# Attention scores recast as per-head-pair products over mixed high/low operands (q_mix, k_mix), with the GpSimd placement and its semaphores reworked

A Trainium2 kernel in raw Bass, reviewed for correctness before it was run.

## The reference

~~~python
import numpy as np
import jax
import jax.numpy as jnp
def _softmax(x, axis=-1):
    return jax.nn.softmax(x, axis=axis)
def _gelu(x):
    return jax.nn.gelu(x, approximate=True)
def _silu(x):
    return jax.nn.silu(x)
def _sigmoid(x):
    return jax.nn.sigmoid(x)
def _layernorm(x, axis=-1, eps=1e-05):
    m = jnp.mean(x, axis=axis, keepdims=True)
    v = jnp.var(x, axis=axis, keepdims=True)
    return (x - m) / jnp.sqrt(v + eps)
def _scatter_add(tgt, idx, src, axis=0):
    return tgt.at[idx].add(src)
def _segment_sum(src, seg, n):
    return jax.ops.segment_sum(src, seg, n)
kernel_name = 'mk_adj_resnorm_d1_adj_r2_5a28fe'
def setup_inputs(seed: int=0):
    np.random.seed(seed)
    _w = jnp.asarray
    def _rec_inputs():
        import jax
        import jax.numpy as jnp
        _gk = jax.random.key(seed)
        x = 7.22e-05 + 1 * jax.random.normal(jax.random.fold_in(_gk, 1), (128, 128, 512), jnp.float32)
        _a = jax.random.bernoulli(jax.random.fold_in(_gk, 2), 0.125, (128, 128, 128))
        _a = jnp.logical_or(_a, jnp.swapaxes(_a, -1, -2))
        _a = jnp.logical_or(_a, jnp.eye(128, dtype=bool))
        _af = _a.astype(jnp.float32)
        _af = _af * jax.random.uniform(jax.random.fold_in(_gk, 3), (128, 128, 128), jnp.float32, 0.05, 4.42607)
        adj = _af
        return (x, adj)
    x, adj = _rec_inputs()
    def _L0_gnn_setup():
        import jax, jax.numpy as jnp
        import numpy as np
        NUM_HEADS = 16
        key = jax.random.key(seed)
        ks = jax.random.split(key, 7)
        B, N, D = (16, 256, 512)
        return {'x': jax.random.normal(ks[0], (B, N, D), dtype=jnp.float32), 'spatial_encoding': jax.random.normal(ks[1], (B, N, N), dtype=jnp.float32), 'edge_encoding': jax.random.normal(ks[2], (B, N, N), dtype=jnp.float32), 'Wq': jax.random.normal(ks[3], (D, D), dtype=jnp.float32) * D ** (-0.5), 'Wk': jax.random.normal(ks[4], (D, D), dtype=jnp.float32) * D ** (-0.5), 'Wv': jax.random.normal(ks[5], (D, D), dtype=jnp.float32) * D ** (-0.5), 'Wo': jax.random.normal(ks[6], (D, D), dtype=jnp.float32) * D ** (-0.5)}
    _L0_gnn_all = _L0_gnn_setup()
    _L0_gnn_in = {k: v for k, v in _L0_gnn_all.items() if k in ('Wq', 'Wk', 'Wv', 'Wo')}
    del _L0_gnn_all
    return {'x': x, 'adj': adj, 'L0_gnn_Wq': _L0_gnn_in['Wq'], 'L0_gnn_Wk': _L0_gnn_in['Wk'], 'L0_gnn_Wv': _L0_gnn_in['Wv'], 'L0_gnn_Wo': _L0_gnn_in['Wo']}
def reference(x, adj, L0_gnn_Wq, L0_gnn_Wk, L0_gnn_Wv, L0_gnn_Wo):
    import jax
    import jax.numpy as jnp
    def _L0_gnn_ref(x, spatial_encoding, edge_encoding, Wq, Wk, Wv, Wo):
        import jax, jax.numpy as jnp
        import numpy as np
        NUM_HEADS = 16
        B, N, D = x.shape
        H = NUM_HEADS
        hd = D // H
        scale = D ** (-0.5)
        def split_heads(t):
            return t.reshape(B, N, H, hd).transpose(0, 2, 1, 3)
        q = split_heads(x @ Wq.T)
        k = split_heads(x @ Wk.T)
        v = split_heads(x @ Wv.T)
        bias = (spatial_encoding + edge_encoding)[:, None]
        a = jnp.einsum('bhnd,bhmd->bhnm', q, k) * scale + bias
        row_nonzero = jnp.any(a != 0, axis=-1, keepdims=True)
        a = jnp.where(row_nonzero, a, -jnp.inf)
        p = jax.nn.softmax(a, axis=-1)
        p = jnp.where(jnp.isnan(p), 0.0, p)
        o = jnp.einsum('bhnm,bhmd->bhnd', p, v)
        o = o.transpose(0, 2, 1, 3).reshape(B, N, D)
        return o @ Wo.T
    x = _layernorm(x + _L0_gnn_ref(x, adj, adj, L0_gnn_Wq, L0_gnn_Wk, L0_gnn_Wv, L0_gnn_Wo), axis=-1)
    return x
_drawn_inputs = setup_inputs
def setup_inputs(seed=0):
    import zlib
    import numpy as np
    out = dict(_drawn_inputs(seed))
    spreads = {}
    factors = {}
    for name, (base, spread) in spreads.items():
        noise = np.random.default_rng([zlib.crc32(name.encode()), seed]).standard_normal(out[name].shape)
        drawn = base * np.exp(spread * noise) if base else spread * noise
        out[name] = jnp.asarray(drawn.astype(out[name].dtype))
    for name, factor in factors.items():
        out[name] = (out[name] * factor).astype(out[name].dtype)
    return out
~~~

## The kernel before

This version passed the check below.

~~~python
from contextlib import ExitStack
import concourse.bass as bass
from concourse import mybir
F32 = mybir.dt.float32
F32R = mybir.dt.float32r
ALU = mybir.AluOpType
ACT = mybir.ActivationFunctionType
AX = mybir.AxisListType
P = 128
GRAPHS = 128
NODES = 128
D = 512
HEADS = 16
HD = D // HEADS
CH = D // P
TILES = CH
TH = HEADS // TILES
GG = 4
GROUPS = GRAPHS // GG
SPG = TILES * GG
PAIR = 2
STEPS = PAIR * SPG
ITERS = GROUPS // PAIR
SCALE = float(D) ** -0.5
EPS = 1e-5
BIG = 3.0e38
INF = float("inf")
PLAN = [("q", 1, 0), ("v", 0, 1), ("v", 1, 1), ("k", 2, 0),
        ("q", 2, 0), ("o", 0, -1), ("o", 1, -1), ("k", 3, 0),
        ("q", 3, 0), ("o", 2, -1), ("o", 3, -1), ("k", 0, 1),
        ("q", 0, 1), ("v", 2, 1), ("v", 3, 1), ("k", 1, 1)]
FIRST = [("k", 0), ("q", 0), ("v", 0), ("v", 1), ("v", 2), ("v", 3), ("k", 1)]
ORDER = "kqvo"
WEIGHT = {"q": 0, "k": 1, "v": 2, "o": 3}
SPLIT_STEPS = (9, 10, 13, 14)
ADJ_AT = 13
LN_LAG = 6
DRAIN = 10 + LN_LAG + 1
class Step:
    def __init__(self, m, r):
        self.m, self.r = m, r
        self.r16 = r % SPG
        self.par = (r // SPG) % PAIR
        self.t = self.r16 // GG
        self.i = r % GG
    def times(self, per, const):
        return self.m * per + const
    def _count(self, per, const, most):
        n = self.m * per + const
        if isinstance(self.m, int) and not 0 < n <= most:
            return None
        return n
    def quad(self, lag):
        return self._count(STEPS, self.r - lag + 1, GROUPS * SPG)
    def phase(self, lag):
        return self._count(PAIR * TILES, self.r // GG - lag + 1, GROUPS * TILES)
    def group(self, ahead):
        return self._count(PAIR, self.r // SPG + ahead + 1, GROUPS)
    def product(self, lag):
        r = self.r - lag
        kind, index, ahead = PLAN[r % SPG]
        g = r // SPG + ahead
        n = self._count(PAIR * GG, GG * g + index + 1, GRAPHS)
        return None if n is None else (kind, index, g % PAIR, n)
def o_slot(tile, par):
    return tile if tile or not par else TILES
def build(nc, xt_d, x_d, adj_d, wq_d, wk_d, wv_d, wo_d, out_d):
    ctx = ExitStack()
    with ctx:
        def sb(name, shape, dt=F32):
            return ctx.enter_context(nc.sbuf_tensor(name, shape, dt))
        def bank(name):
            return ctx.enter_context(nc.psum_tensor(name, [P, 512], F32))
        def sem(name):
            return ctx.enter_context(nc.semaphore(name))
        w_hi = sb("w_hi", [P, 4, CH, D], F32R)
        w_lo = sb("w_lo", [P, 4, CH, D], F32R)
        xt_raw = sb("xt_raw", [P, 2, 512])
        xt_hi = sb("xt_hi", [P, PAIR, CH, 512], F32R)
        xt_lo = sb("xt_lo", [P, PAIR, CH, 512], F32R)
        q_hi = sb("q_hi", [P, 2, 512], F32R)
        q_lo = sb("q_lo", [P, 2, 512], F32R)
        k_hi = sb("k_hi", [P, 512], F32R)
        k_lo = sb("k_lo", [P, 512], F32R)
        kd_hi = sb("kd_hi", [P, 2, GG, TH * NODES], F32R)
        kd_lo = sb("kd_lo", [P, 2, GG, TH * NODES], F32R)
        v_sb = sb("v_sb", [P, PAIR, GG, D])
        x_sb = sb("x_sb", [P, GG, D])
        adj_sb = sb("adj_sb", [P, PAIR, GG, NODES])
        neg_a = sb("neg_a", [P, 2, TH, NODES])
        e_sb = sb("e_sb", [P, 2, TH, NODES])
        e_t = sb("e_t", [P, 2, TH, NODES])
        o_hi = sb("o_hi", [P, TILES + 1, 512], F32R)
        o_lo = sb("o_lo", [P, TILES + 1, 512], F32R)
        ident = sb("ident", [P, P])
        constants = sb("constants", [P, 5])
        ones, eps, minus_half, one_and_half, minus_one = (constants[:, c:c + 1] for c in range(5))
        neg_max = sb("neg_max", [P, 2, TH])
        neg_min = sb("neg_min", [P, 2, TH])
        sums = sb("sums", [P, 2, TH])
        recip = sb("recip", [P, 2, TH])
        abs_max = sb("abs_max", [P, 2, TH])
        nonzero = sb("nonzero", [P, 2, TH])
        r_inv = sb("r_inv", [P, 2, TH])
        ln_stats = sb("ln_stats", [P, 6])
        mean_var = sb("mean_var", [P, GG, 2])
        ln_tmp = sb("ln_tmp", [P, 7])
        rstd = sb("rstd", [P, GG])
        shift = sb("shift", [P, GG])
        ps_w = [bank("ps_w0"), bank("ps_w1")]
        ps_s = [bank("ps_s0"), bank("ps_s1")]
        ps_t = [bank("ps_t0"), bank("ps_t1")]
        ps_o = [bank("ps_o0"), bank("ps_o1")]
        consts = sem("consts")
        CONSTS = 7
        zeroed = sem("zeroed")
        w_loaded = {(kind, c): sem(f"w{kind}_loaded{c}") for kind in ORDER for c in range(CH)}
        w_hi_done = sem("w_hi_done")
        w_lo_done = sem("w_lo_done")
        xt_staged = {(g, c): sem(f"xt_staged{g}{c}") for g in range(PAIR) for c in range(CH)}
        xt_loaded = [sem(f"xt_loaded{n}") for n in range(2)]
        x_loaded = sem("x_loaded")
        adj_loaded = [sem(f"adj_loaded{n}") for n in range(PAIR)]
        adj_done = sem("adj_done")
        xt_hi_done = sem("xt_hi_done")
        xt_lo_done = sem("xt_lo_done")
        made = {kind: sem(f"{kind}_made") for kind in "qkvo"}
        v_copied = sem("v_copied")
        q_hi_done = sem("q_hi_done")
        q_lo_done = sem("q_lo_done")
        k_hi_done = sem("k_hi_done")
        k_lo_done = sem("k_lo_done")
        kd_done = sem("kd_done")
        scores_done = sem("scores_done")
        biased = sem("biased")
        min_done = sem("min_done")
        exp_done = sem("exp_done")
        turned = sem("turned")
        turned_copied = sem("turned_copied")
        values_done = sem("values_done")
        abs_done = sem("abs_done")
        nonzero_done = sem("nonzero_done")
        recip_done = sem("recip_done")
        r_done = sem("r_done")
        normalised = sem("normalised")
        o_hi_done = sem("o_hi_done")
        o_lo_done = sem("o_lo_done")
        added = sem("added")
        stats_done = sem("stats_done")
        mean_done = sem("mean_done")
        pool_step = sem("pool_step")
        rstd_done = sem("rstd_done")
        normed = sem("normed")
        stored = sem("stored")
        def iterations(eng, step):
            for r in range(STEPS):
                step(Step(0, r))
            with eng.Fori(1, ITERS - 1) as m:
                for r in range(STEPS):
                    step(Step(m, r))
            for r in range(STEPS + DRAIN):
                step(Step(ITERS - 1, r))
        w_stage = {"k": v_sb[:, 1], "q": x_sb[:, :, :], "v": v_sb[:, 0], "o": v_sb[:, 1]}
        xt_stage = {(g, c): buffer[:, c % 2].rearrange("p a b -> p (a b)")
                    for g, c, buffer in ((0, 0, neg_a), (0, 1, neg_a), (0, 2, e_sb), (0, 3, e_sb), (1, 0, e_t), (1, 1, e_t))}
        xt_stage[1, 2] = xt_raw[:, 0, :]
        xt_stage[1, 3] = xt_raw[:, 1, :]
        block = ctx.enter_context(nc.Block())
        @block.sync
        def _(sp):
            def stage_w(kind, c):
                sp.dma_start(w_stage[kind][:, c], {"q": wq_d, "k": wk_d, "v": wv_d, "o": wo_d}[kind][:, c]
                             ).then_inc(w_loaded[kind, c], 16)
            def stage_chunk(g, c):
                sp.dma_start(xt_stage[g, c], xt_d[g, c]).then_inc(xt_staged[g, c], 16)
            for c in range(CH):
                stage_chunk(0, c)
                stage_w("k", c)
            for c in range(CH):
                stage_w("q", c)
            for c in range(CH):
                stage_w("v", c)
            sp.dma_start(adj_sb[:, 0], adj_d[0]).then_inc(adj_loaded[0], 16)
            for c in range(CH):
                stage_chunk(1, c)
            for c in range(CH):
                if c == 0:
                    sp.wait_ge(w_hi_done, CH)
                    sp.wait_ge(w_lo_done, CH)
                stage_w("o", c)
            def step(s):
                g = s.r // SPG
                for c in range(CH):
                    if s.r16 == (0 if c < 2 else SPLIT_STEPS[c - 2] + 2) and (n := s.group(2)) is not None:
                        before = s.times(PAIR * CH, CH * (g + 2) + c - 1)
                        sp.wait_ge(xt_hi_done, before)
                        sp.wait_ge(xt_lo_done, before)
                        sp.dma_start(xt_raw[:, c % 2, :], xt_d[n - 1, c]).then_inc(xt_loaded[c % 2], 16)
                if s.r16 == 0 and (n := s.group(1)) is not None:
                    if (n1 := s.quad(1)) is not None:
                        sp.wait_ge(biased, n1)
                    sp.dma_start(adj_sb[:, 1 - s.par], adj_d[n - 1]).then_inc(adj_loaded[1 - s.par], 16)
                if (p := s.product(LN_LAG)) is not None and p[0] == "o":
                    sp.wait_ge(normed, p[3])
                    sp.dma_start(out_d[s.times(PAIR, (s.r - LN_LAG) // SPG - 1), :, p[1], :],
                                 x_sb[:, p[1], :]).then_inc(stored, 16)
                if s.r16 == 1 and (n := s.group(-1)) is not None:
                    if s.group(-2) is not None:
                        sp.wait_ge(stored, s.times(16 * GG * PAIR, 16 * GG * (g - 1)))
                    sp.dma_start(x_sb[:, :, :], x_d[n - 1]).then_inc(x_loaded, 16)
            sp.wait_ge(w_hi_done, 2 * CH)
            sp.wait_ge(w_lo_done, 2 * CH)
            iterations(sp, step)
            sp.wait_ge(stored, 16 * GRAPHS)
        @block.gpsimd
        def _(pool):
            pool.memset(ident[:, :], 0.0).then_inc(consts, 1)
            pool.memset(ones, 1.0).then_inc(consts, 1)
            pool.memset(eps, EPS).then_inc(consts, 1)
            pool.memset(minus_half, -0.5).then_inc(consts, 1)
            pool.memset(one_and_half, 1.5).then_inc(consts, 1)
            pool.memset(minus_one, -1.0).then_inc(consts, 1)
            pool.memset(kd_hi[:, :, :, :].bitcast(F32), 0.0).then_inc(zeroed, 1)
            pool.wait_ge(consts, 6)
            pool.affine_select(out=ident[:, :], in_=ident[:, :], compare_op=ALU.not_equal, fill=1.0,
                               base=0, pattern=[[-1, P]], channel_multiplier=1).then_inc(consts, 1)
            def spread(slot):
                for dense, diagonal in ((k_hi, kd_hi), (k_lo, kd_lo)):
                    for h in range(TH):
                        rows = slice(HD * h, HD * (h + 1))
                        out = diagonal[rows, slot, :, h * NODES:(h + 1) * NODES]
                        block = dense[rows, :].bitcast(F32).rearrange("p (g n) -> p g n", g=GG)
                        if dense is k_hi and h == 0:
                            pool.tensor_tensor(out, block, constants[rows, 0:1].unsqueeze(2).to_broadcast([HD, GG, NODES]),
                                               ALU.mult)
                        else:
                            last = pool.tensor_scalar(out, block, 1.0, 0.0, ALU.mult, ALU.add)
                last.then_inc(kd_done, 1)
            pool.wait_ge(zeroed, 2)
            pool.wait_ge(consts, CONSTS)
            pool.wait_ge(k_hi_done, 1)
            pool.wait_ge(k_lo_done, 1)
            spread(0)
            def latest(s, kind, lag):
                for more in range(lag, lag + 2 * SPG):
                    if (p := s.product(more)) is not None and p[0] == kind:
                        return p[3]
            def step(s):
                g = s.r // SPG
                def min_count(const):
                    n = s.times(PAIR * CH, const)
                    return min(n, CH * GROUPS) if isinstance(n, int) else n
                if s.r16 - 1 in SPLIT_STEPS and s.group(2) is not None:
                    c = SPLIT_STEPS.index(s.r16 - 1)
                    n = s.times(PAIR * CH, CH * (g + 2) + c + 1)
                    pool.wait_ge(kd_done, latest(s, "k", 2))
                    pool.wait_ge(xt_hi_done, n)
                    pool.tensor_tensor(xt_lo[:, s.par, c, :], xt_raw[:, c % 2, :],
                                       xt_hi[:, s.par, c, :].bitcast(F32), ALU.subtract).then_inc(xt_lo_done, 1)
                if (p := s.product(1)) is not None and p[0] == "k":
                    pool.wait_ge(k_hi_done, p[3])
                    pool.wait_ge(k_lo_done, p[3])
                    if (n1 := s.quad(1)) is not None:
                        pool.wait_ge(scores_done, n1)
                    pool.wait_ge(xt_lo_done, min_count(CH * (g + 2) + sum(step + 1 <= s.r16 for step in SPLIT_STEPS)))
                    if (n1 := latest(s, "o", 4)) is not None:
                        pool.wait_ge(rstd_done, n1)
                    spread(p[1] % 2)
                if (p := s.product(3)) is not None and p[0] == "o":
                    i = p[1]
                    ve, minus_mean, y, vy, vyy, half, rest = (ln_tmp[:, c:c + 1] for c in range(7))
                    before = GG * ((s.r - 3) // SPG - 1) + i
                    def own(c):
                        pool.wait_ge(pool_step, s.times(8 * PAIR * GG, 8 * before + c))
                    pool.wait_ge(kd_done, latest(s, "k", 1))
                    if not (isinstance(p[3], int) and p[3] == 1):
                        pool.wait_ge(rstd_done, p[3] - 1)
                    pool.wait_ge(mean_done, p[3])
                    pool.tensor_tensor(ve, mean_var[:, i, 1:2], eps, ALU.add).then_inc(pool_step, 1)
                    pool.tensor_tensor(minus_mean, mean_var[:, i, 0:1], minus_one, ALU.mult).then_inc(pool_step, 1)
                    own(1)
                    pool.tensor_tensor(y, ve, minus_half, ALU.pow).then_inc(pool_step, 1)
                    own(3)
                    pool.tensor_tensor(vy, ve, y, ALU.mult).then_inc(pool_step, 1)
                    own(4)
                    pool.tensor_tensor(vyy, vy, y, ALU.mult).then_inc(pool_step, 1)
                    own(5)
                    pool.tensor_tensor(half, vyy, minus_half, ALU.mult).then_inc(pool_step, 1)
                    own(6)
                    pool.tensor_tensor(rest, half, one_and_half, ALU.add).then_inc(pool_step, 1)
                    own(7)
                    pool.tensor_tensor(rstd[:, i:i + 1], y, rest, ALU.mult).then_inc(pool_step, 1)
                    own(8)
                    pool.tensor_tensor(shift[:, i:i + 1], minus_mean, rstd[:, i:i + 1], ALU.mult).then_inc(rstd_done, 1)
            iterations(pool, step)
        @block.tensor
        def _(pe):
            def split_product(out, chunks, lhs_hi, lhs_lo, rhs_hi, rhs_lo, before=None):
                for c in range(chunks):
                    if before:
                        before(c)
                    pe.matmul(out, lhs_lo(c), rhs_hi(c), start=(c == 0), stop=False)
                    pe.matmul(out, lhs_hi(c), rhs_lo(c), start=False, stop=False)
                for c in range(chunks):
                    last = pe.matmul(out, lhs_hi(c), rhs_hi(c), start=False, stop=(c == chunks - 1))
                return last
            def weight_product(kind, index, par, out, before=None):
                w, cols = WEIGHT[kind], slice(index * P, (index + 1) * P)
                if kind in "qk":
                    last = split_product(out, CH, lambda c: w_hi[:, w, c, cols], lambda c: w_lo[:, w, c, cols],
                                         lambda c: xt_hi[:, par, c, :], lambda c: xt_lo[:, par, c, :], before)
                elif kind == "v":
                    last = split_product(out, CH, lambda c: xt_hi[:, par, c, cols], lambda c: xt_lo[:, par, c, cols],
                                         lambda c: w_hi[:, w, c, :], lambda c: w_lo[:, w, c, :], before)
                else:
                    last = split_product(out, CH, lambda c: o_hi[:, o_slot(c, par), cols],
                                         lambda c: o_lo[:, o_slot(c, par), cols],
                                         lambda c: w_hi[:, w, c, :], lambda c: w_lo[:, w, c, :], before)
                last.then_inc(made[kind], 1)
            released = {"v": v_copied, "k": k_lo_done, "q": q_lo_done, "o": added}
            for u, (kind, index) in enumerate(FIRST):
                def before(c):
                    n = CH * ORDER.index(kind) + c + 1
                    if kind == "k":
                        pe.wait_ge(xt_hi_done, c + 1)
                        pe.wait_ge(xt_lo_done, c + 1)
                    pe.wait_ge(w_hi_done, n)
                    pe.wait_ge(w_lo_done, n)
                if u >= 2:
                    k2, i2 = FIRST[u - 2]
                    pe.wait_ge(released[k2], i2 + 1)
                weight_product(kind, index, 0, ps_w[(u + 1) % 2][:, :], before if index == 0 else None)
            pe.wait_ge(consts, CONSTS)
            def step(s):
                b = s.r % 2
                if s.quad(0) is not None:
                    if s.i == 0:
                        pe.wait_ge(kd_done, s.phase(0))
                        pe.wait_ge(q_lo_done, s.phase(0))
                    if (n := s.quad(2)) is not None:
                        pe.wait_ge(biased, n)
                    slot, nodes = s.t % 2, slice(s.i * NODES, (s.i + 1) * NODES)
                    split_product(ps_s[b][:, :], 1, lambda c: q_hi[:, slot, nodes], lambda c: q_lo[:, slot, nodes],
                                  lambda c: kd_hi[:, slot, s.i, :], lambda c: kd_lo[:, slot, s.i, :]
                                  ).then_inc(scores_done, 1)
                if (n := s.quad(2)) is not None:
                    if (n4 := s.quad(4)) is not None:
                        pe.wait_ge(turned_copied, n4)
                    pe.wait_ge(normalised, n)
                    for h in range(TH):
                        last = pe.transpose(ps_t[b][:, h * P:(h + 1) * P], e_sb[:, b, h, :], ident[:, :])
                    last.then_inc(turned, 1)
                if (p := s.product(0)) is not None:
                    kind, index, par, n = p
                    for lag in range(2, SPG, 2):
                        if (p2 := s.product(lag)) is not None:
                            pe.wait_ge(released[p2[0]], p2[3])
                            break
                    if kind == "v" and index == 0:
                        pe.wait_ge(xt_hi_done, s.times(PAIR * CH, CH * (s.r // SPG + 2)))
                        pe.wait_ge(xt_lo_done, s.times(PAIR * CH, CH * (s.r // SPG + 2)))
                    if kind == "o" and index == 0:
                        if not isinstance(s.m, int) or s.m == 0:
                            pe.wait_ge(w_hi_done, 4 * CH)
                            pe.wait_ge(w_lo_done, 4 * CH)
                        pe.wait_ge(o_hi_done, s.times(PAIR * TILES, TILES * (s.r // SPG)))
                        pe.wait_ge(o_lo_done, s.times(PAIR * TILES, TILES * (s.r // SPG)))
                    weight_product(kind, index, par, ps_w[b][:, :])
                if (n := s.quad(2)) is not None:
                    r2 = s.r - 2
                    par, t, i = (r2 // SPG) % PAIR, (r2 % SPG) // GG, r2 % GG
                    if r2 % SPG < GG:
                        pe.wait_ge(v_copied, s.times(PAIR * GG, GG * (r2 // SPG) + i + 1))
                    if i == 0 and (n1 := s.phase(2)) is not None:
                        pe.wait_ge(o_lo_done, n1)
                    pe.wait_ge(turned_copied, n)
                    for h in range(TH):
                        cols = slice((TH * t + h) * HD, (TH * t + h + 1) * HD)
                        last = pe.matmul(ps_o[(r2 // GG) % 2][HD * h:HD * (h + 1), i * P:(i + 1) * P], v_sb[:, par, i, cols],
                                         e_t[:, b, h, :], start=True, stop=True)
                    last.then_inc(values_done, 1)
            iterations(pe, step)
        @block.scalar
        def _(act):
            def copy(out, in_, scale=1.0):
                return act.activation(out, in_, ACT.Copy, scale=scale)
            def take(kind, index, par, n, in_, later):
                act.wait_ge(made[kind], n)
                if kind == "v":
                    copy(v_sb[:, par, index, :], in_).then_inc(v_copied, 1)
                elif kind == "q":
                    copy(q_hi[:, index % 2, :], in_, SCALE).then_inc(q_hi_done, 1)
                elif kind == "k":
                    if later:
                        act.wait_ge(kd_done, n - 1)
                    copy(k_hi[:, :], in_).then_inc(k_hi_done, 1)
            def weight_hi(kind, c):
                act.wait_ge(w_loaded[kind, c], 16)
                copy(w_hi[:, WEIGHT[kind], c, :], w_stage[kind][:, c]).then_inc(w_hi_done, 1)
            def staged_hi(g, c):
                act.wait_ge(xt_staged[g, c], 16)
                copy(xt_hi[:, g, c, :], xt_stage[g, c]).then_inc(xt_hi_done, 1)
            def first(u):
                kind, index = FIRST[u]
                take(kind, index, 0, index + 1, ps_w[(u + 1) % 2][:, :], False)
            for c in range(CH):
                staged_hi(0, c)
                weight_hi("k", c)
            for c in range(CH):
                weight_hi("q", c)
            first(0)
            for c in range(CH):
                weight_hi("v", c)
            first(1)
            first(2)
            for c in range(CH):
                staged_hi(1, c)
            first(3)
            for c in range(CH):
                weight_hi("o", c)
            first(4)
            first(5)
            def step(s):
                b = s.r % 2
                if (p := s.product(1)) is not None and p[0] != "o":
                    kind, index, par, n = p
                    if isinstance(s.m, int) and s.m == 0 and (kind, par, index) == ("v", 1, 0):
                        act.wait_ge(w_lo_done, 4 * CH)
                    take(kind, index, par, n, ps_w[1 - b][:, :], True)
                if (n := s.quad(2)) is not None:
                    if (n4 := s.quad(4)) is not None:
                        act.wait_ge(values_done, n4)
                    act.wait_ge(turned, n)
                    copy(e_t[:, b].rearrange("p a b -> p (a b)"), ps_t[b][:, :]).then_inc(turned_copied, 1)
                if (n := s.quad(0)) is not None:
                    if (n2 := s.quad(2)) is not None:
                        act.wait_ge(turned, n2)
                    act.wait_ge(biased, n)
                    for h in range(TH):
                        last = act.activation(e_sb[:, b, h, :], neg_a[:, b, h, :], ACT.Exp, scale=-1.0,
                                              bias=neg_max[:, b, h:h + 1],
                                              accum_out=sums[:, b, h:h + 1])
                    last.then_inc(exp_done, 1)
                if s.r16 in SPLIT_STEPS and s.group(2) is not None:
                    c = SPLIT_STEPS.index(s.r16)
                    g = s.r // SPG
                    if c == 0:
                        act.wait_ge(made["q"], s.times(PAIR * TILES, TILES * (g + 1)))
                    act.wait_ge(xt_loaded[c % 2], s.times(16 * PAIR * 2, 16 * (2 * g + c // 2 + 1)))
                    copy(xt_hi[:, s.par, c, :], xt_raw[:, c % 2, :]).then_inc(xt_hi_done, 1)
                if s.i == 2 and (n := s.phase(1)) is not None:
                    f = s.r // GG - 1
                    g, t = f // TILES, f % TILES
                    free = s._count(PAIR * GG, GG * (g if t else g - 1), GRAPHS)
                    if free is not None:
                        act.wait_ge(made["o"], free)
                    act.wait_ge(values_done, s.quad(3))
                    copy(o_hi[:, o_slot(t, g % PAIR), :], ps_o[f % 2][:, :]).then_inc(o_hi_done, 1)
                if (p := s.product(LN_LAG)) is not None and p[0] == "o":
                    act.wait_ge(rstd_done, p[3])
                    row = x_sb[:, p[1], :]
                    act.activation(row, row, ACT.Identity, scale=rstd[:, p[1]:p[1] + 1],
                                   bias=shift[:, p[1]:p[1] + 1]).then_inc(normed, 1)
            iterations(act, step)
        @block.vector
        def _(dve):
            def rest(out, whole, hi):
                return dve.tensor_tensor(out, whole, hi.bitcast(F32), ALU.subtract)
            def x_lo(par, c, n, whole):
                dve.wait_ge(xt_hi_done, n)
                rest(xt_lo[:, par, c, :], whole, xt_hi[:, par, c, :]).then_inc(xt_lo_done, 1)
            def double_adj(par):
                adj = adj_sb[:, par].rearrange("p a b -> p (a b)")
                dve.tensor_scalar(adj, adj, 2.0, None, ALU.mult).then_inc(adj_done, 1)
            def take_lo(kind, index, n, in_, later):
                if kind == "q":
                    dve.wait_ge(q_hi_done, n)
                    dve.scalar_tensor_tensor(out=q_lo[:, index % 2, :], in0=in_, scalar=SCALE,
                                             in1=q_hi[:, index % 2, :].bitcast(F32), op0=ALU.mult,
                                             op1=ALU.subtract).then_inc(q_lo_done, 1)
                elif kind == "k":
                    if later:
                        dve.wait_ge(kd_done, n - 1)
                    dve.wait_ge(k_hi_done, n)
                    rest(k_lo[:, :], in_, k_hi[:, :]).then_inc(k_lo_done, 1)
            def weight_lo(kind, c):
                dve.wait_ge(w_hi_done, CH * ORDER.index(kind) + c + 1)
                w = WEIGHT[kind]
                rest(w_lo[:, w, c, :], w_stage[kind][:, c], w_hi[:, w, c, :]).then_inc(w_lo_done, 1)
            dve.memset(kd_lo[:, :, :, :].bitcast(F32), 0.0).then_inc(zeroed, 1)
            for c in range(CH):
                x_lo(0, c, c + 1, xt_stage[0, c])
                weight_lo("k", c)
            for c in range(CH):
                weight_lo("q", c)
            take_lo("k", 0, 1, ps_w[1][:, :], False)
            for c in range(CH):
                weight_lo("v", c)
            take_lo("q", 0, 1, ps_w[0][:, :], False)
            for c in range(CH):
                x_lo(1, c, CH + c + 1, xt_stage[1, c])
            for c in range(CH):
                weight_lo("o", c)
            dve.wait_ge(adj_loaded[0], 16)
            double_adj(0)
            def step(s):
                b = s.r % 2
                g = s.r // SPG
                if s.i == 3 and (n := s.phase(1)) is not None:
                    f = s.r // GG - 1
                    slot = o_slot(f % TILES, (f // TILES) % PAIR)
                    dve.wait_ge(o_hi_done, n)
                    rest(o_lo[:, slot, :], ps_o[f % 2][:, :], o_hi[:, slot, :]).then_inc(o_lo_done, 1)
                if (n := s.quad(0)) is not None:
                    dve.wait_ge(scores_done, n)
                    if s.r16 == 0:
                        dve.wait_ge(adj_done, s.group(0))
                    if (n2 := s.quad(2)) is not None:
                        dve.wait_ge(exp_done, n2)
                aggr = (p := s.product(3)) is not None and p[0] == "o"
                if aggr:
                    dve.wait_ge(stats_done, p[3])
                a = 1 - b
                def bias(h):
                    return dve.tensor_tensor_reduce(
                        out=neg_a[:, b, h, :], in0=ps_s[b][:, h * NODES:(h + 1) * NODES],
                        in1=adj_sb[:, s.par, s.i, :], scale=-1.0, scalar=INF, op0=ALU.add, op1=ALU.min,
                        accum_out=neg_max[:, b, h:h + 1])
                if (n := s.quad(1)) is not None:
                    n3 = s.quad(3)
                    if n3 is not None:
                        dve.wait_ge(abs_done, n3)
                    dve.wait_ge(biased, n)
                    dve.tensor_reduce(neg_min[:, a], neg_a[:, a], AX.X, ALU.max).then_inc(min_done, 1)
                    if n3 is not None:
                        dve.wait_ge(r_done, n3)
                    dve.wait_ge(exp_done, n)
                    dve.reciprocal(recip[:, a], sums[:, a]).then_inc(recip_done, 1)
                if s.quad(0) is not None:
                    bias(0)
                if aggr:
                    dve.bn_aggr(mean_var[:, p[1], :], ln_stats[:, :]).then_inc(mean_done, 1)
                if (n := s.quad(1)) is not None:
                    if n3 is not None:
                        dve.wait_ge(nonzero_done, n3)
                    dve.wait_ge(min_done, n)
                    dve.scalar_tensor_tensor(out=abs_max[:, a], in0=neg_max[:, a], scalar=-1.0, in1=neg_min[:, a],
                                             op0=ALU.mult, op1=ALU.max).then_inc(abs_done, 1)
                if s.quad(0) is not None:
                    bias(1)
                if (n := s.quad(1)) is not None:
                    dve.wait_ge(abs_done, n)
                    dve.tensor_scalar(nonzero[:, a], abs_max[:, a], 0.0, None, ALU.is_gt).then_inc(nonzero_done, 1)
                if s.quad(0) is not None:
                    bias(2)
                if (n := s.quad(1)) is not None:
                    if n3 is not None:
                        dve.wait_ge(normalised, n3)
                    dve.wait_ge(nonzero_done, n)
                    dve.wait_ge(recip_done, n)
                    dve.scalar_tensor_tensor(out=r_inv[:, a], in0=recip[:, a], scalar=0.0, in1=nonzero[:, a],
                                             op0=ALU.max, op1=ALU.mult).then_inc(r_done, 1)
                if s.quad(0) is not None:
                    bias(3).then_inc(biased, 1)
                if (n := s.quad(1)) is not None:
                    dve.wait_ge(r_done, n)
                    dve.scalar_tensor_tensor(out=e_sb[:, a], in0=e_sb[:, a], scalar=BIG,
                                             in1=r_inv[:, a].unsqueeze(2).to_broadcast([P, TH, NODES]),
                                             op0=ALU.min, op1=ALU.mult).then_inc(normalised, 1)
                if (p := s.product(1)) is not None:
                    kind, index, par, n = p
                    if kind == "o":
                        if index == 0:
                            dve.wait_ge(x_loaded, s.times(16 * PAIR, 16 * ((s.r - 1) // SPG)))
                        dve.wait_ge(made["o"], n)
                        row = x_sb[:, index, :]
                        dve.tensor_tensor(row, ps_w[1 - b][:, :], row, ALU.add).then_inc(added, 1)
                    else:
                        take_lo(kind, index, n, ps_w[1 - b][:, :], True)
                if (p := s.product(2)) is not None and p[0] == "o":
                    n = p[3]
                    dve.wait_ge(added, n)
                    if not (isinstance(n, int) and n == 1):
                        dve.wait_ge(mean_done, n - 1)
                    dve.bn_stats(ln_stats[:, :], x_sb[:, p[1], :]).then_inc(stats_done, 1)
                if s.r16 == ADJ_AT and s.group(1) is not None:
                    dve.wait_ge(adj_loaded[1 - s.par], s.times(16, 16 * (s.par + 1)))
                    double_adj(1 - s.par)
            iterations(dve, step)
def kernel(x, adj, L0_gnn_Wq, L0_gnn_Wk, L0_gnn_Wv, L0_gnn_Wo):
    import numpy as np
    import concourse.bacc as bacc
    from concourse.bass_utils import run_bass_kernel_spmd
    x, adj = np.asarray(x), np.asarray(adj)
    def turned(w):
        return np.ascontiguousarray(np.asarray(w).T.reshape(CH, P, D).transpose(1, 0, 2))
    xg = x.reshape(GROUPS, GG, NODES, D)
    arrays = {
        "xt": np.ascontiguousarray(xg.reshape(GROUPS, GG * NODES, CH, P).transpose(0, 2, 3, 1)),
        "x": np.ascontiguousarray(xg.transpose(0, 2, 1, 3)),
        "adj": np.ascontiguousarray(adj.reshape(GROUPS, GG, NODES, NODES).transpose(0, 2, 1, 3)),
        "wq": turned(L0_gnn_Wq),
        "wk": turned(L0_gnn_Wk),
        "wv": turned(L0_gnn_Wv),
        "wo": turned(L0_gnn_Wo),
    }
    nc = bacc.Bacc("TRN2", target_bir_lowering=False, num_devices=1)
    aps = [nc.dram_tensor(name, a.shape, F32, kind="ExternalInput").ap() for name, a in arrays.items()]
    out = nc.dram_tensor("out", [GROUPS, NODES, GG, D], F32, kind="ExternalOutput").ap()
    build(nc, *aps, out)
    r = run_bass_kernel_spmd(nc, [arrays], core_ids=[0])
    got = r.results[0]["out"]
    return np.ascontiguousarray(got.transpose(0, 2, 1, 3)).reshape(GRAPHS, NODES, D)
~~~

## The change

The split-precision score product used three 512-column matmuls per graph and head tile against block-diagonal kd_hi and kd_lo. The new version works on pairs of heads, which need only 64 contraction rows. One full-height matmul computes both cross terms, because q_mix holds q_lo in the pair's own rows and q_hi in the other half, against k_hi and k_lo in k_mix. A second 64-row matmul adds the hi·hi term, so streamed columns fall from 1536 to 1024 per score tile and SBUF use shrinks.

~~~diff
--- before.py
+++ after.py
@@ -14,8 +14,10 @@
 HD = D // HEADS
 CH = D // P
 TILES = CH
 TH = HEADS // TILES
+PAIRS = TH // 2
+HALF = P // 2
 GG = 4
 GROUPS = GRAPHS // GG
 SPG = TILES * GG
 PAIR = 2
@@ -78,13 +80,12 @@
         xt_raw = sb("xt_raw", [P, 2, 512])
         xt_hi = sb("xt_hi", [P, PAIR, CH, 512], F32R)
         xt_lo = sb("xt_lo", [P, PAIR, CH, 512], F32R)
         q_hi = sb("q_hi", [P, 2, 512], F32R)
-        q_lo = sb("q_lo", [P, 2, 512], F32R)
+        q_mix = sb("q_mix", [P, 2, PAIRS, 512], F32R)
         k_hi = sb("k_hi", [P, 512], F32R)
         k_lo = sb("k_lo", [P, 512], F32R)
-        kd_hi = sb("kd_hi", [P, 2, GG, TH * NODES], F32R)
-        kd_lo = sb("kd_lo", [P, 2, GG, TH * NODES], F32R)
+        k_mix = sb("k_mix", [P, 2, GG, PAIRS, 2 * NODES], F32R)
         v_sb = sb("v_sb", [P, PAIR, GG, D])
         x_sb = sb("x_sb", [P, GG, D])
         adj_sb = sb("adj_sb", [P, PAIR, GG, NODES])
         neg_a = sb("neg_a", [P, 2, TH, NODES])
@@ -129,9 +130,10 @@
         q_hi_done = sem("q_hi_done")
         q_lo_done = sem("q_lo_done")
         k_hi_done = sem("k_hi_done")
         k_lo_done = sem("k_lo_done")
-        kd_done = sem("kd_done")
+        k_mixed = sem("k_mixed")
+        q_mixed = sem("q_mixed")
         scores_done = sem("scores_done")
         biased = sem("biased")
         min_done = sem("min_done")
         exp_done = sem("exp_done")
@@ -219,61 +221,89 @@
             pool.memset(eps, EPS).then_inc(consts, 1)
             pool.memset(minus_half, -0.5).then_inc(consts, 1)
             pool.memset(one_and_half, 1.5).then_inc(consts, 1)
             pool.memset(minus_one, -1.0).then_inc(consts, 1)
-            pool.memset(kd_hi[:, :, :, :].bitcast(F32), 0.0).then_inc(zeroed, 1)
+            pool.memset(k_mix[:, 0].bitcast(F32), 0.0).then_inc(zeroed, 1)
             pool.wait_ge(consts, 6)
             pool.affine_select(out=ident[:, :], in_=ident[:, :], compare_op=ALU.not_equal, fill=1.0,
                                base=0, pattern=[[-1, P]], channel_multiplier=1).then_inc(consts, 1)
-            def spread(slot):
-                for dense, diagonal in ((k_hi, kd_hi), (k_lo, kd_lo)):
-                    for h in range(TH):
-                        rows = slice(HD * h, HD * (h + 1))
-                        out = diagonal[rows, slot, :, h * NODES:(h + 1) * NODES]
-                        block = dense[rows, :].bitcast(F32).rearrange("p (g n) -> p g n", g=GG)
-                        if dense is k_hi and h == 0:
-                            pool.tensor_tensor(out, block, constants[rows, 0:1].unsqueeze(2).to_broadcast([HD, GG, NODES]),
-                                               ALU.mult)
-                        else:
-                            last = pool.tensor_scalar(out, block, 1.0, 0.0, ALU.mult, ALU.add)
-                last.then_inc(kd_done, 1)
+            def place(parts):
+                for n, (out, in_) in enumerate(parts):
+                    in_ = in_.bitcast(F32).rearrange("p (g n) -> p g n", g=GG)
+                    if n == 0:
+                        one = constants[0:HD, 0:1]
+                        pool.tensor_tensor(out, in_, one.unsqueeze(2).to_broadcast([HD, GG, NODES]), ALU.mult)
+                    else:
+                        last = pool.tensor_scalar(out, in_, 1.0, 0.0, ALU.mult, ALU.add)
+                return last
+            def mix_k(slot):
+                parts = []
+                for p in range(PAIRS):
+                    for j in range(2):
+                        home = HALF * p + HD * j
+                        away = HALF * (1 - p) + HD * j
+                        cols = slice(j * NODES, (j + 1) * NODES)
+                        parts.append((k_mix[home:home + HD, slot, :, p, cols], k_hi[home:home + HD, :]))
+                        parts.append((k_mix[away:away + HD, slot, :, p, cols], k_lo[home:home + HD, :]))
+                place(parts).then_inc(k_mixed, 1)
+            def mix_q(slot):
+                parts = []
+                for p in range(PAIRS):
+                    for j in range(2):
+                        home = HALF * p + HD * j
+                        away = HALF * (1 - p) + HD * j
+                        parts.append((q_mix[away:away + HD, slot, p, :].rearrange("p (g n) -> p g n", g=GG),
+                                      q_hi[home:home + HD, slot, :]))
+                place(parts).then_inc(q_mixed, 1)
             pool.wait_ge(zeroed, 2)
             pool.wait_ge(consts, CONSTS)
             pool.wait_ge(k_hi_done, 1)
             pool.wait_ge(k_lo_done, 1)
-            spread(0)
+            mix_k(0)
+            pool.wait_ge(q_hi_done, 1)
+            mix_q(0)
             def latest(s, kind, lag):
                 for more in range(lag, lag + 2 * SPG):
                     if (p := s.product(more)) is not None and p[0] == kind:
                         return p[3]
             def step(s):
                 g = s.r // SPG
+                def parts_placed(lag):
+                    pool.wait_ge(k_mixed, latest(s, "k", lag))
+                    pool.wait_ge(q_mixed, latest(s, "q", lag))
+                def wide_done():
+                    split = sum(step + 1 <= s.r16 for step in SPLIT_STEPS)
+                    pool.wait_ge(xt_lo_done, min_count(CH * (g + 2) + split))
+                    if (n1 := latest(s, "o", 4)) is not None:
+                        pool.wait_ge(rstd_done, n1)
                 def min_count(const):
                     n = s.times(PAIR * CH, const)
                     return min(n, CH * GROUPS) if isinstance(n, int) else n
                 if s.r16 - 1 in SPLIT_STEPS and s.group(2) is not None:
                     c = SPLIT_STEPS.index(s.r16 - 1)
                     n = s.times(PAIR * CH, CH * (g + 2) + c + 1)
-                    pool.wait_ge(kd_done, latest(s, "k", 2))
+                    parts_placed(2)
                     pool.wait_ge(xt_hi_done, n)
                     pool.tensor_tensor(xt_lo[:, s.par, c, :], xt_raw[:, c % 2, :],
                                        xt_hi[:, s.par, c, :].bitcast(F32), ALU.subtract).then_inc(xt_lo_done, 1)
                 if (p := s.product(1)) is not None and p[0] == "k":
                     pool.wait_ge(k_hi_done, p[3])
                     pool.wait_ge(k_lo_done, p[3])
                     if (n1 := s.quad(1)) is not None:
                         pool.wait_ge(scores_done, n1)
-                    pool.wait_ge(xt_lo_done, min_count(CH * (g + 2) + sum(step + 1 <= s.r16 for step in SPLIT_STEPS)))
-                    if (n1 := latest(s, "o", 4)) is not None:
-                        pool.wait_ge(rstd_done, n1)
-                    spread(p[1] % 2)
+                    wide_done()
+                    mix_k(p[1] % 2)
+                if (p := s.product(1)) is not None and p[0] == "q":
+                    pool.wait_ge(q_hi_done, p[3])
+                    wide_done()
+                    mix_q(p[1] % 2)
                 if (p := s.product(3)) is not None and p[0] == "o":
                     i = p[1]
                     ve, minus_mean, y, vy, vyy, half, rest = (ln_tmp[:, c:c + 1] for c in range(7))
                     before = GG * ((s.r - 3) // SPG - 1) + i
                     def own(c):
                         pool.wait_ge(pool_step, s.times(8 * PAIR * GG, 8 * before + c))
-                    pool.wait_ge(kd_done, latest(s, "k", 1))
+                    parts_placed(1)
                     if not (isinstance(p[3], int) and p[3] == 1):
                         pool.wait_ge(rstd_done, p[3] - 1)
                     pool.wait_ge(mean_done, p[3])
                     pool.tensor_tensor(ve, mean_var[:, i, 1:2], eps, ALU.add).then_inc(pool_step, 1)
@@ -334,16 +364,21 @@
             def step(s):
                 b = s.r % 2
                 if s.quad(0) is not None:
                     if s.i == 0:
-                        pe.wait_ge(kd_done, s.phase(0))
+                        pe.wait_ge(k_mixed, s.phase(0))
+                        pe.wait_ge(q_mixed, s.phase(0))
                         pe.wait_ge(q_lo_done, s.phase(0))
                     if (n := s.quad(2)) is not None:
                         pe.wait_ge(biased, n)
                     slot, nodes = s.t % 2, slice(s.i * NODES, (s.i + 1) * NODES)
-                    split_product(ps_s[b][:, :], 1, lambda c: q_hi[:, slot, nodes], lambda c: q_lo[:, slot, nodes],
-                                  lambda c: kd_hi[:, slot, s.i, :], lambda c: kd_lo[:, slot, s.i, :]
-                                  ).then_inc(scores_done, 1)
+                    for p in range(PAIRS):
+                        rows = slice(HALF * p, HALF * (p + 1))
+                        out = ps_s[b][:, p * 2 * NODES:(p + 1) * 2 * NODES]
+                        pe.matmul(out, q_mix[:, slot, p, nodes], k_mix[:, slot, s.i, p, :], start=True, stop=False)
+                        last = pe.matmul(out, q_hi[rows, slot, nodes], k_mix[rows, slot, s.i, p, :], start=False,
+                                         stop=True)
+                    last.then_inc(scores_done, 1)
                 if (n := s.quad(2)) is not None:
                     if (n4 := s.quad(4)) is not None:
                         pe.wait_ge(turned_copied, n4)
                     pe.wait_ge(normalised, n)
@@ -391,9 +426,9 @@
                 elif kind == "q":
                     copy(q_hi[:, index % 2, :], in_, SCALE).then_inc(q_hi_done, 1)
                 elif kind == "k":
                     if later:
-                        act.wait_ge(kd_done, n - 1)
+                        act.wait_ge(k_mixed, n - 1)
                     copy(k_hi[:, :], in_).then_inc(k_hi_done, 1)
             def weight_hi(kind, c):
                 act.wait_ge(w_loaded[kind, c], 16)
                 copy(w_hi[:, WEIGHT[kind], c, :], w_stage[kind][:, c]).then_inc(w_hi_done, 1)
@@ -474,21 +509,24 @@
                 dve.tensor_scalar(adj, adj, 2.0, None, ALU.mult).then_inc(adj_done, 1)
             def take_lo(kind, index, n, in_, later):
                 if kind == "q":
                     dve.wait_ge(q_hi_done, n)
-                    dve.scalar_tensor_tensor(out=q_lo[:, index % 2, :], in0=in_, scalar=SCALE,
-                                             in1=q_hi[:, index % 2, :].bitcast(F32), op0=ALU.mult,
-                                             op1=ALU.subtract).then_inc(q_lo_done, 1)
+                    for p in range(PAIRS):
+                        rows = slice(HALF * p, HALF * (p + 1))
+                        last = dve.scalar_tensor_tensor(out=q_mix[rows, index % 2, p, :], in0=in_[rows, :],
+                                                        scalar=SCALE, in1=q_hi[rows, index % 2, :].bitcast(F32),
+                                                        op0=ALU.mult, op1=ALU.subtract)
+                    last.then_inc(q_lo_done, 1)
                 elif kind == "k":
                     if later:
-                        dve.wait_ge(kd_done, n - 1)
+                        dve.wait_ge(k_mixed, n - 1)
                     dve.wait_ge(k_hi_done, n)
                     rest(k_lo[:, :], in_, k_hi[:, :]).then_inc(k_lo_done, 1)
             def weight_lo(kind, c):
                 dve.wait_ge(w_hi_done, CH * ORDER.index(kind) + c + 1)
                 w = WEIGHT[kind]
                 rest(w_lo[:, w, c, :], w_stage[kind][:, c], w_hi[:, w, c, :]).then_inc(w_lo_done, 1)
-            dve.memset(kd_lo[:, :, :, :].bitcast(F32), 0.0).then_inc(zeroed, 1)
+            dve.memset(k_mix[:, 1].bitcast(F32), 0.0).then_inc(zeroed, 1)
             for c in range(CH):
                 x_lo(0, c, c + 1, xt_stage[0, c])
                 weight_lo("k", c)
             for c in range(CH):
~~~

## The check

The check is the build for the chip, then a run in the instruction-level simulator with its race detector on. The run must end, and the outputs must be finite and agree with the reference within bounds. The ways it can end:

A. it passes
B. a data race: two accesses to the same memory (SBUF, PSUM or DRAM) that nothing orders, a PSUM bank conflict among them
C. a semaphore race: a wait that different increments can meet, or an increment or clear that is not ordered with a wait and can change what the wait sees
D. deadlock or hang: instructions wait on each other for ever, whether the build finds the cycle, the simulator stops, or the run times out
E. NaN or inf turns up in an output or on the way
F. wrong values: finite, but they differ from the reference by more than the check allows
G. a read of memory that was never written or still holds another tile's data, or an access out of bounds
H. the build refuses the kernel: no space, an operand or instruction that the hardware rules do not allow, or a check of the builder such as low-precision accumulation
I. the chip stops the program with an error

## The review, before the run

**Algebra and layout.** For pair p and member j, `home = 64p + 32j` and `away = 64(1-p) + 32j`.
- `k_mix` holds k_hi at home and k_lo at away, both in column block j. The rest of each slot is zero from the two memsets.
- `q_mix[:, slot, p]` holds q_lo in rows 64p to 64p+63 (DVE) and q_hi in the other half (GpSimd).
- The first matmul gives q_lo·k_hi + q_hi·k_lo. The second, on `rows`, gives q_hi·k_hi.
- Head 2p+j lands at column (2p+j)·128, which is where `bias(h)` reads. All 128 rows of q_mix are written before use.

**PSUM.** Both pair groups share bank `ps_s[b]`. The p=1 `start=True` clears the written-bits of the whole bank, but group p=0 has already ended with `stop=True`, and only bits are cleared (the Trainium skill, "PSUM — Partial Sum Buffer"). The two 64-row matmuls use disjoint row tiles in one bank, but a full 128-row matmul always lies between them. DVE reuse is still guarded by `pe.wait_ge(biased, n)`.

**q_mix and q_hi reuse.**
- The product q(t+2) is issued on PE after all of phase t's scores. Its `made["q"]` gates ACT's write of q_hi, and `q_hi_done` gates both DVE and GpSimd, so no writer overtakes PE's reads.
- GpSimd's new read of q_hi is closed too. PE waits `q_mixed >= phase(0)` at the start of phase t, before it issues q(t+2), and ACT waits on that product.
- DVE and GpSimd write disjoint partitions of q_mix.

**k_mix reuse.** `mix_k` keeps its wait on `scores_done` at quad(1). ACT and DVE wait `k_mixed >= n-1` before overwriting k_hi and k_lo. The zeroing of both slots is covered by `pool.wait_ge(zeroed, 2)`.

**Counts.** The prologue mixes k0 and q0 (one increment each). The steps add 127 of each, for 128 in all. `phase(0)` runs 1 to 128. In the drain, `latest` reaches back at most 22 steps (r=45 to k3 at r=23), inside its 32-step window.

**GpSimd schedule by r16.**
- mix_k runs at 0, 4, 8, 12 and mix_q at 1, 5, 9, 13.
- LN runs at 8, 9, 12, 13 and xt_lo at 10, 11, 14, 15.
- `wide_done` at r=9 asks for LN o0 (lag 4), finished at r=8. At r=13 it asks for o2, finished at r=12, and for 8+2=10 xt_lo increments in the first group, which is what exists.
- At m=14, r=17 it asks for 124, and 8+29·4=124 exist. The last iteration is capped at 128.
- `parts_placed(2)` at r=10 names k3 and q3, mixed at r=8 and r=9. `parts_placed(1)` comes after the same step's mix. All of these self-waits point backwards in program order.

**Deadlock.**
- Phases 1, 2, 3 and the next 0 start at steps 4, 8, 12 and 16. Their q parts are placed at GpSimd steps 1, 5, 9 and 13.
- Each placement needs only the product one step earlier and ACT's early `take`.
- LN at GpSimd step 12 needs DVE step 12, which needs PE step 12, which needs GpSimd step 9. No cycle appears.
- The prologue's wait on `q_hi_done` depends only on the first two products.

**Operand rules.**
- The n=0 `tensor_tensor` reads both inputs from partition 0, including `constants[0:HD, 0:1]`, so the input starts agree even when the output is at 64.
- DVE's split q_lo has one PSUM and one SBUF input, both at 0 or both at 64, so the hang rule for two SBUF inputs does not apply.
- Outputs remain F32R. SBUF drops by 12 KiB per partition.

**Numerics.** These are the same three terms, cross terms first, accumulated in fp32.

**Least trusted place.** GpSimd copies now move data between quadrants, for example `q_hi[0:32]` to `q_mix[64:96]`; every earlier placement stayed in its own rows. The 64-row float32r matmul at partition 64 is also new. Starts of 0/32/64/96 look legal, GpSimd never reads what it placed, and the final increment follows all parts in queue order.

Chances: A 76%, B 7%, C 2%, D 3%, E 1%, F 3%, G 1%, H 6%, I 1%.

Forecast: A

## The result

The version failed with a data race.

~~~text
PsumBankConflict: PSUM bank conflict (core 0): PE WRITE(ps_s0) and the earlier PE WRITE(ps_s0) both use PSUM bank 2, partitions 0-31, and nothing orders them: the earlier instruction is PE instruction #86 and engine PE is only synchronized with PE instructions through #60. PSUM collision: two Tensor Engine matmuls from different row tiles (stationary operands at SBUF partitions 0 and 64, tiling mode 64x128) write the same PSUM bank quadrant (partitions 0-127 and 0-127) without ordering. The PE array runs different row tiles of one tiling mode concurrently; on trn2 this is NRT error 1004 (PSUM_COLLISION) at 4 or more fp32 columns per matmul and silently wrong sums at 1-2 columns. Order the two with a semaphore wait, or put them on different banks. (neuron-cc's scheduler fences such pairs, in a pass concourse does not run; Tile serializes the accesses to each PSUM bank.)
Prior Instruction I-1655 :  PE Matmult out=[dt.float32@ps_s0_set:[[512, 128], [1, 256]]] in=[dt.float32r@k_mix_set:[[4096, 64], [1, 256]], dt.float32r@q_hi_set:[[1024, 64], [1, 128]]] start_tensor_calc=False stop_tensor_calc=True tile_size=(64, 128) tile_position=(0, 0) 
Current Instruction I-1657 :  PE Matmult out=[dt.float32@ps_s0_set+256:[[512, 128], [1, 256]]] in=[dt.float32r@k_mix_set+262400:[[4096, 64], [1, 256]], dt.float32r@q_hi_set+65536:[[1024, 64], [1, 128]]] start_tensor_calc=False stop_tensor_calc=True tile_size=(64, 128) tile_position=(64, 0)  update:S[scores_done]++1
~~~

## The repair

A later version passed the same check. Against the failing version:

~~~diff
--- before.py
+++ after.py
@@ -80,7 +80,7 @@
         xt_raw = sb("xt_raw", [P, 2, 512])
         xt_hi = sb("xt_hi", [P, PAIR, CH, 512], F32R)
         xt_lo = sb("xt_lo", [P, PAIR, CH, 512], F32R)
-        q_hi = sb("q_hi", [P, 2, 512], F32R)
+        q_hi = sb("q_hi", [P, 2, PAIRS, 512], F32R)
         q_mix = sb("q_mix", [P, 2, PAIRS, 512], F32R)
         k_hi = sb("k_hi", [P, 512], F32R)
         k_lo = sb("k_lo", [P, 512], F32R)
@@ -222,6 +222,7 @@
             pool.memset(minus_half, -0.5).then_inc(consts, 1)
             pool.memset(one_and_half, 1.5).then_inc(consts, 1)
             pool.memset(minus_one, -1.0).then_inc(consts, 1)
+            pool.memset(q_hi[:, :, :, :].bitcast(F32), 0.0).then_inc(zeroed, 1)
             pool.memset(k_mix[:, 0].bitcast(F32), 0.0).then_inc(zeroed, 1)
             pool.wait_ge(consts, 6)
             pool.affine_select(out=ident[:, :], in_=ident[:, :], compare_op=ALU.not_equal, fill=1.0,
@@ -252,9 +253,9 @@
                         home = HALF * p + HD * j
                         away = HALF * (1 - p) + HD * j
                         parts.append((q_mix[away:away + HD, slot, p, :].rearrange("p (g n) -> p g n", g=GG),
-                                      q_hi[home:home + HD, slot, :]))
+                                      q_hi[home:home + HD, slot, p, :]))
                 place(parts).then_inc(q_mixed, 1)
-            pool.wait_ge(zeroed, 2)
+            pool.wait_ge(zeroed, 3)
             pool.wait_ge(consts, CONSTS)
             pool.wait_ge(k_hi_done, 1)
             pool.wait_ge(k_lo_done, 1)
@@ -372,10 +373,9 @@
                         pe.wait_ge(biased, n)
                     slot, nodes = s.t % 2, slice(s.i * NODES, (s.i + 1) * NODES)
                     for p in range(PAIRS):
-                        rows = slice(HALF * p, HALF * (p + 1))
                         out = ps_s[b][:, p * 2 * NODES:(p + 1) * 2 * NODES]
                         pe.matmul(out, q_mix[:, slot, p, nodes], k_mix[:, slot, s.i, p, :], start=True, stop=False)
-                        last = pe.matmul(out, q_hi[rows, slot, nodes], k_mix[rows, slot, s.i, p, :], start=False,
+                        last = pe.matmul(out, q_hi[:, slot, p, nodes], k_mix[:, slot, s.i, p, :], start=False,
                                          stop=True)
                     last.then_inc(scores_done, 1)
                 if (n := s.quad(2)) is not None:
@@ -424,7 +424,10 @@
                 if kind == "v":
                     copy(v_sb[:, par, index, :], in_).then_inc(v_copied, 1)
                 elif kind == "q":
-                    copy(q_hi[:, index % 2, :], in_, SCALE).then_inc(q_hi_done, 1)
+                    for p in range(PAIRS):
+                        rows = slice(HALF * p, HALF * (p + 1))
+                        last = copy(q_hi[rows, index % 2, p, :], in_[rows, :], SCALE)
+                    last.then_inc(q_hi_done, 1)
                 elif kind == "k":
                     if later:
                         act.wait_ge(k_mixed, n - 1)
@@ -446,6 +449,7 @@
             first(0)
             for c in range(CH):
                 weight_hi("v", c)
+            act.wait_ge(zeroed, 3)
             first(1)
             first(2)
             for c in range(CH):
@@ -513,7 +517,7 @@
                     for p in range(PAIRS):
                         rows = slice(HALF * p, HALF * (p + 1))
                         last = dve.scalar_tensor_tensor(out=q_mix[rows, index % 2, p, :], in0=in_[rows, :],
-                                                        scalar=SCALE, in1=q_hi[rows, index % 2, :].bitcast(F32),
+                                                        scalar=SCALE, in1=q_hi[rows, index % 2, p, :].bitcast(F32),
                                                         op0=ALU.mult, op1=ALU.subtract)
                     last.then_inc(q_lo_done, 1)
                 elif kind == "k":
~~~

## Which parts matter

Each of these was run through the same check:

- only the part of the repair at lines 83 to 83 (from `q_hi = sb("q_hi", [P, 2, 512], F32R)`) of the failing version: was refused by the build ("ValueError: Input dims and shape must have the same length. input_dims = [["p"], ["g", "n"]], input_shape = [32, 2, 512] /   line 217, in build: @block.gpsimd /   line 263, in _: mix_q(0)")
- only the part of the repair at lines 225 to 225 (from `pool.memset(k_mix[:, 0].bitcast(F32), 0.0).then_inc(zeroed, 1)`) of the failing version: was refused by the build ("IndexError: too many indices for AP: access pattern is 3-dimensional, but 4 were indexed /   line 649, in kernel: build(nc, *aps, out) /   line 217, in build: @block.gpsimd")
- only the part of the repair at lines 255 to 257 (from `q_hi[home:home + HD, slot, :]))`) of the failing version: was refused by the build ("IndexError: too many indices for AP: access pattern is 3-dimensional, but 4 were indexed /   line 648, in kernel: build(nc, *aps, out) /   line 217, in build: @block.gpsimd")
- only the part of the repair at lines 375 to 378 (from `rows = slice(HALF * p, HALF * (p + 1))`) of the failing version: was refused by the build ("IndexError: too many indices for AP: access pattern is 3-dimensional, but 4 were indexed /   line 326, in build: @block.tensor /   line 416, in _: iterations(pe, step)")
- only the part of the repair at lines 427 to 427 (from `copy(q_hi[:, index % 2, :], in_, SCALE).then_inc(q_hi_done, 1)`) of the failing version: was refused by the build ("IndexError: too many indices for AP: access pattern is 3-dimensional, but 4 were indexed /   line 418, in build: @block.scalar /   line 452, in _: first(1)")
- only the part of the repair at lines 449 to 516 (from `first(1)`) of the failing version: was refused by the build ("IndexError: too many indices for AP: access pattern is 3-dimensional, but 4 were indexed /   line 649, in kernel: build(nc, *aps, out) /   line 501, in build: @block.vector")

## Why

**The fault.** The score loop in the PE step issues, for each head pair, one full-height matmul and then one over half the rows:

`rows = slice(HALF * p, HALF * (p + 1))`
`out = ps_s[b][:, p * 2 * NODES:(p + 1) * 2 * NODES]`
`last = pe.matmul(out, q_hi[rows, slot, nodes], k_mix[rows, slot, s.i, p, :], start=False, stop=True)`

For p=0 the operands start at partition 0, for p=1 at partition 64. These are two row tiles of the 64x128 tiling mode. Both outputs cover partitions 0 to 127 of one bank: columns 0 to 255 for p=0 and 256 to 511 for p=1. Disjoint columns do not separate them, because the conflict is per bank and quadrant.

The message names exactly this pair: `tile_position=(0, 0)` into `ps_s0_set`, and `tile_position=(64, 0)` into `ps_s0_set+256`. The `k_mix` offset 262400 is 64·4096 + 256, the p=1 block of slot 0, graph 0.

The seven `FIRST` products take 12 matmuls each, 84 in all. If the tool counts only matmuls, from 1, then #85 is the first score step's p=0 cross-term matmul and #86 its p=0 half-row matmul. The latest product PE has seen consumed is the fifth, through `released` for `("v", 2)`, which ends at matmul 60. That agrees with "through #60". Nothing PE waits for between #86 and the p=1 half-row matmul depends on #86.

In code order the p=1 full-height matmul lies between the two. It carries no wait, and the checker does not count it as ordering.

The version before had no such pair: its score matmuls all contracted 128 rows.

**The repair.** `q_hi` gains a pair dimension and is zeroed. ACT fills only pair p's own half. The second matmul becomes `pe.matmul(out, q_hi[:, slot, p, nodes], k_mix[:, slot, s.i, p, :], ...)`. Zeros in the away half cancel the `k_lo` rows, so the product is still q_hi·k_hi. Every score matmul now uses all 128 rows, so two different row tiles no longer exist. This removes the cause; it does not merely quiet the check.

The remaining lines support that one:
- The memset supplies the zeros.
- `act.wait_ge(zeroed, 3)` before `first(1)` puts ACT's first `q_hi` write after the memset. PE's read follows through `q_hi_done` and `q_mixed`.
- `pool.wait_ge(zeroed, 3)` follows the third increment.
- The index changes in `mix_q`, `take` and `take_lo` follow the new shape.

The GpSimd placement across quadrants, the `k_mixed`/`q_mixed` counts and the `k_mix` layout are otherwise unchanged and passed.

**What the parts show.** All six partial runs were refused by the build over the rank of `q_hi`. They show that the parts depend on each other and isolate no line. That the full-height operand is the cure rests on the message, the code and the pass of the whole repair.

**Not settled.** Whether another remedy would pass is not run: a semaphore wait between the two half-row matmuls, or a second bank for p=1. A second bank is not free, since `ps_w`, `ps_s`, `ps_t` and `ps_o` already fill all eight.

## On a chip

The PSUM page of the Trainium skill says that two writes from different row tiles of one tiling mode into one bank and quadrant raise a collision: error 1004 at four or more fp32 columns, and here there are 256. Whether the full-height matmul issued between the two would keep them apart on silicon is not shown here, so harm is not proven for this exact sequence.

## The review in hindsight

The review met the very pair and dismissed it: "The two 64-row matmuls use disjoint row tiles in one bank, but a full 128-row matmul always lies between them." That took a matmul in between for an ordering, with no wait to support it. Its "but" shows that row tiles sharing a bank were seen as a risk; the mistake was the reassurance drawn from the matmul in between.

The review cited the PSUM page for the written-bits but did not apply its row-tile rule, which asks software to synchronise such writes.

The code showed the unsynchronised pair before any run. `rows` starts at 0 and 64, both values of `out` lie in `ps_s[b]`, and no `wait_ge` stands inside the `for p in range(PAIRS)` loop. The closing section came near again with "The 64-row float32r matmul at partition 64 is also new", but asked only whether the start partition was legal. The main distrust went to the GpSimd placement, which the repair kept and which passed. B received 7%.

## What to carry to other kernels

When a change cuts a matmul's contraction to part of the 128 rows, list each matmul's start partition and its PSUM bank. Different row tiles of one tiling mode writing the same bank and quadrant need a semaphore wait or an explicit drain between them, or different banks; disjoint columns do not help, and the checker did not accept another matmul in between as ordering. Zero-padding one operand to full height removes the row tiles (the other operand's matching rows are then read too and must hold written, finite data), and by the Trainium skill's TensorE page a short contraction alone takes as long as a full one, so the padding costs no streamed columns.
